# A change to a kernel

A Trainium2 kernel in Tile. Each change is traced through the code before it is run; then its result is given, and at the end why.

## The kernel

This version passes the check below.

~~~python
from contextlib import ExitStack
import concourse.bass as bass
import concourse.tile as tile
from concourse import mybir
from concourse.masks import make_identity
from concourse._compat import with_exitstack
F32 = mybir.dt.float32
F32R = mybir.dt.float32r
BF16 = mybir.dt.bfloat16
I32 = mybir.dt.int32
U16 = mybir.dt.uint16
AF = mybir.ActivationFunctionType
ALU = mybir.AluOpType
AX = mybir.AxisListType
P = 128
HEADS = 8
HD = 32
GROUP = 4
N_KINDS = 4
EPS = 1e-5
SLOPE = 0.2
NEG_INF = -9000000000000000.0
MASKED = -1e30
FLOOR = 1e28
@with_exitstack
def gnn_kernel(
    ctx: ExitStack,
    tc: tile.TileContext,
    x: bass.AP,
    adj: bass.AP,
    wq: bass.AP,
    bq: bass.AP,
    wk: bass.AP,
    bk: bass.AP,
    wv: bass.AP,
    bv: bass.AP,
    wo: bass.AP,
    bo: bass.AP,
    a_0: bass.AP,
    a_1: bass.AP,
    a_2: bass.AP,
    a_3: bass.AP,
    out: bass.AP,
):
    nc = tc.nc
    B, N, D = x.shape
    NT = N // P
    NC = D // P
    SCALE = HD ** (-0.5)
    HALF = 512
    PAIR = 2
    W = PAIR * P
    LAG = NT + 1
    const = ctx.enter_context(tc.tile_pool(name="const", bufs=1))
    graph = ctx.enter_context(tc.tile_pool(name="graph", bufs=2))
    keys = ctx.enter_context(tc.tile_pool(name="keys", bufs=1))
    work = ctx.enter_context(tc.tile_pool(name="work", bufs=2))
    ptp = ctx.enter_context(tc.tile_pool(name="ptp", bufs=4))
    dram = ctx.enter_context(tc.tile_pool(name="dram", bufs=2, space=bass.MemoryType.DRAM))
    small = ctx.enter_context(tc.tile_pool(name="small", bufs=4))
    ps_s = ctx.enter_context(tc.tile_pool(name="ps_s", bufs=1, space=bass.MemoryType.PSUM))
    ps_e = ctx.enter_context(tc.tile_pool(name="ps_e", bufs=2, space=bass.MemoryType.PSUM))
    ps_tr = ctx.enter_context(tc.tile_pool(name="ps_tr", bufs=2, space=bass.MemoryType.PSUM))
    ps_acc = ctx.enter_context(tc.tile_pool(name="ps_acc", bufs=2, space=bass.MemoryType.PSUM))
    ident = const.tile([P, P], F32, name="ident")
    make_identity(nc, ident)
    bq_t = const.tile([P, NC], F32, name="bq_t")
    bk_t = const.tile([P, NC], F32, name="bk_t")
    a_t = const.tile([P, NC, N_KINDS], F32, name="a_t")
    with nc.allow_non_contiguous_dma(reason="a few hundred elements, once"):
        nc.sync.dma_start(out=bq_t, in_=bq.rearrange("(c p) -> p c", p=P))
        nc.sync.dma_start(out=bk_t, in_=bk.rearrange("(c p) -> p c", p=P))
        for k, a in enumerate((a_0, a_1, a_2, a_3)):
            nc.sync.dma_start(out=a_t[:, :, k], in_=a.rearrange("(c p) o -> p (c o)", p=P))
    bv_t = const.tile([P, D], F32, name="bv_t")
    bo_t = const.tile([P, D], F32, name="bo_t")
    nc.sync.dma_start(out=bv_t, in_=bv.partition_broadcast(P))
    nc.sync.dma_start(out=bo_t, in_=bo.partition_broadcast(P))
    def transposed_weight(w, name):
        rows = work.tile([P, NC, D], F32, tag="p", name=f"{name}_rows", bufs=3)
        nc.sync.dma_start(out=rows, in_=w.rearrange("(c p) f -> p c f", p=P))
        wt = const.tile([P, NC, D], F32, name=name)
        tr = ps_tr.tile([P, 4, P], F32, tag="tr", name=f"{name}_tr")
        for fc in range(NC):
            for oc in range(NC):
                nc.tensor.transpose(tr[:, fc * NC + oc, :], rows[:, oc, fc * P : (fc + 1) * P], ident)
        nc.vector.tensor_copy(wt.rearrange("p c f -> p (c f)"), tr.rearrange("p c f -> p (c f)"))
        return wt
    wqT = transposed_weight(wq, "wqT")
    wkT = transposed_weight(wk, "wkT")
    wvT = transposed_weight(wv, "wvT")
    woT = transposed_weight(wo, "woT")
    def norm_of(mv, n, tag):
        g = nc.gpsimd
        shape = [P, n]
        ve = small.tile(shape, F32, tag=f"ve{tag}")
        g.tensor_scalar(ve, mv[:, :, 1], EPS, None, ALU.add)
        half = small.tile(shape, F32, tag=f"half{tag}")
        g.tensor_scalar(half, ve, -0.5, None, ALU.mult)
        first = small.tile(shape, I32, tag=f"first{tag}")
        g.tensor_scalar(first, ve.bitcast(I32), -0.5, float(0x5F3759DF), ALU.mult, ALU.add)
        r = small.tile(shape, F32, tag=f"r{tag}")
        g.tensor_copy(r, first.bitcast(F32))
        for _ in range(4):
            sq = small.tile(shape, F32, tag=f"sq{tag}")
            g.tensor_tensor(sq, r, r, ALU.mult)
            g.tensor_tensor(sq, sq, half, ALU.mult)
            g.tensor_scalar(sq, sq, 1.5, None, ALU.add)
            g.tensor_tensor(r, r, sq, ALU.mult)
        shift = small.tile(shape, F32, tag=f"shift{tag}")
        g.tensor_tensor(shift, mv[:, :, 0], r, ALU.mult)
        g.tensor_scalar(shift, shift, -1.0, None, ALU.mult)
        return r, shift
    def stats_of(xt, mv):
        st = small.tile([P, nc.vector.BN_STATS_DIM], F32, tag="bnst")
        nc.vector.bn_stats(out=st, in_=xt)
        nc.vector.bn_aggr(out=mv, in_=st)
    qds, kds, vs, keysets = {}, {}, {}, {}
    class Pair:
        def __init__(self, b, i):
            self.b, self.i = b, i
            self.cols = slice(i * W, (i + 1) * W)
        def load(self):
            self.x = work.tile([P, PAIR, D], F32, tag="xin")
            nc.sync.dma_start(
                out=self.x, in_=x[self.b, self.cols, :].rearrange("(t p) d -> p t d", p=P)
            )
        def stats(self):
            if self.i == 0:
                b = self.b
                qds[b] = dram.tile([NC, GROUP, 2, HD, N], F32, tag="qd", name=f"qd_{b}")
                kds[b] = dram.tile([NC, GROUP, 2, 2, HD, N], F32, tag="kd", name=f"kd_{b}")
                vs[b] = graph.tile([P, NT, D], F32, tag="v", name=f"v_{b}")
            mv = small.tile([P, PAIR, nc.vector.BN_AGGR_DIM], F32, tag="mv0")
            for t in range(PAIR):
                stats_of(self.x[:, t, :], mv[:, t, :])
            self.norm = norm_of(mv, PAIR, "0")
        def normed(self):
            r, shift = self.norm
            self.h = work.tile([P, PAIR, D], F32, tag="h0", bufs=1)
            for t in range(PAIR):
                nc.scalar.activation(
                    self.h[:, t, :], self.x[:, t, :], AF.Relu,
                    bias=shift[:, t : t + 1], scale=r[:, t : t + 1],
                )
        def turn(self):
            tr = ps_acc.tile([P, NC, PAIR, P], F32, tag="acc", name="trn0")
            for c in range(NC):
                for t in range(PAIR):
                    nc.tensor.transpose(tr[:, c, t, :], self.h[:, t, c * P : (c + 1) * P], ident)
            self.hT = work.tile([P, NC, W], F32, tag="hT")
            nc.scalar.copy(self.hT, tr.rearrange("p c t n -> p c (t n)"))
        def project(self, oc, which):
            wT, bias = ((wkT, bk_t), (wqT, bq_t))[which]
            ps = ps_acc.tile([P, W], F32, tag="acc", name="proj")
            for fc in range(NC):
                nc.tensor.matmul(
                    ps,
                    lhsT=wT[:, fc, oc * P : (oc + 1) * P],
                    rhs=self.hT[:, fc, :],
                    start=(fc == 0),
                    stop=(fc == NC - 1),
                )
            hi = work.tile([P, W], F32R, tag="hi")
            lo = work.tile([P, W], F32R, tag="lo")
            nc.scalar.activation(hi, ps, AF.Identity, bias=bias[:, oc : oc + 1])
            nc.vector.scalar_tensor_tensor(
                lo, ps, bias[:, oc : oc + 1], hi.bitcast(F32), ALU.add, ALU.subtract
            )
            for part, src in enumerate((hi, lo)):
                rows = src.bitcast(F32)
                if which == 0:
                    for twice in range(2):
                        nc.sync.dma_start(out=kds[self.b][oc, :, part, twice, :, self.cols], in_=rows)
                else:
                    nc.sync.dma_start(out=qds[self.b][oc, :, part, :, self.cols], in_=rows)
        def values(self):
            ps = ps_acc.tile([P, PAIR, D], F32, tag="acc", name="vproj")
            for t in range(PAIR):
                for fc in range(NC):
                    nc.tensor.matmul(
                        ps[:, t, :],
                        lhsT=self.hT[:, fc, t * P : (t + 1) * P],
                        rhs=wvT[:, fc, :],
                        start=(fc == 0),
                        stop=(fc == NC - 1),
                    )
            nc.vector.tensor_tensor(
                vs[self.b][:, self.i * PAIR : (self.i + 1) * PAIR, :],
                ps,
                bv_t.unsqueeze(1).to_broadcast([P, PAIR, D]),
                ALU.add,
            )
    def load_key(b, h):
        kt = keys.tile([P, N], F32R, tag=f"k{h}", name=f"k{h}_{b}")
        nc.sync.dma_start(
            out=kt.bitcast(F32),
            in_=kds[b][h // GROUP, h % GROUP].rearrange("l w d n -> (l w d) n"),
        )
        keysets.setdefault(b, {})[h] = kt
    h1s, h1Ts = {}, {}
    class Attend:
        def __init__(self, b, t):
            self.b, self.t = b, t
            self.rows = slice(t * P, (t + 1) * P)
            self.probs, self.turned = {}, {}
        def load(self):
            self.qt = work.tile([P, HEADS, P], F32R, tag="qt")
            for twice in range(2):
                nc.sync.dma_start(
                    out=self.qt[twice * 2 * HD : (twice + 1) * 2 * HD].bitcast(F32),
                    in_=qds[self.b].rearrange("c r l d n -> (l d) (c r) n")[:, :, self.rows],
                )
            self.adj = work.tile([P, N], I32, tag="adj")
            nc.sync.dma_start(out=self.adj, in_=adj[self.b, self.rows, :])
            self.xb = work.tile([P, D], F32, tag="xb")
            nc.sync.dma_start(out=self.xb, in_=x[self.b, self.rows, :])
        def mask(self):
            code = work.tile([P, N], BF16, tag="code0", bufs=1)
            nc.gpsimd.tensor_scalar(code, self.adj, 5.0, -1.0, ALU.min, ALU.max)
            nc.gpsimd.tensor_tensor(self.xb, self.xb, bo_t, ALU.add)
            self.neg = work.tile([P, N], BF16, tag="neg")
            nc.vector.tensor_scalar(self.neg, code, 0.0, MASKED, ALU.is_equal, ALU.mult)
            self.sums = small.tile([P, HEADS], F32, tag="sums")
            self.oT = work.tile([P, NC, P], F32, tag="oT")
        def scores(self, h):
            self.ps = ps_s.tile([P, N], F32, tag="s", name="s")
            for nh in range(N // HALF):
                cols = slice(nh * HALF, (nh + 1) * HALF)
                nc.tensor.matmul(
                    self.ps[:, cols],
                    lhsT=self.qt[:, h, :],
                    rhs=keysets[self.b][h][:, cols],
                    start=True,
                    stop=True,
                )
        def softmax_max(self, h):
            p = work.tile([P, N], F32, tag="p", bufs=3)
            self.nmx = small.tile([P, 1], F32, tag="nmx")
            nc.vector.tensor_tensor_reduce(
                out=p, in0=self.ps, in1=self.neg, scale=-SCALE, scalar=FLOOR,
                op0=ALU.add, op1=ALU.min, accum_out=self.nmx,
            )
            self.probs[h] = p
        def softmax_exp(self, h):
            p = self.probs[h]
            nc.scalar.activation(
                p, p, AF.Exp, bias=self.nmx, scale=-1.0, accum_out=self.sums[:, h : h + 1]
            )
        def turn(self, h, half):
            if half == 0:
                self.turned[h] = ptp.tile([P, NT, P], F32, tag="pT", name="pT")
            turn_half(self.probs[h], self.turned[h], half)
        def reciprocals(self, g):
            rec = small.tile([P, GROUP], F32, tag="rec")
            nc.vector.tensor_scalar(rec, self.sums[:, g * GROUP : (g + 1) * GROUP], 1e-30, None, ALU.max)
            nc.vector.reciprocal(rec, rec)
            wide = work.tile([P, GROUP, HD], F32, tag="wide", bufs=1)
            nc.vector.tensor_copy(wide, rec.unsqueeze(2).to_broadcast([P, GROUP, HD]))
            tr = ps_acc.tile([P, P], F32, tag="acc", name="trr")
            nc.tensor.transpose(tr, wide.rearrange("p g d -> p (g d)"), ident)
            self.recT = work.tile([P, P], F32, tag="recT", bufs=1)
            nc.scalar.copy(self.recT, tr)
        def combine(self, g):
            heads = range(g * GROUP, (g + 1) * GROUP)
            self.o = ps_acc.tile([P, P], F32, tag="acc", name="o")
            for j in range(NT):
                for h in heads:
                    r = slice((h % GROUP) * HD, (h % GROUP + 1) * HD)
                    nc.tensor.matmul(
                        self.o[r, :],
                        lhsT=vs[self.b][:, j, h * HD : (h + 1) * HD],
                        rhs=self.turned[h][:, j, :],
                        start=(j == 0),
                        stop=(j == NT - 1),
                    )
        def combined(self, g):
            nc.vector.tensor_tensor(self.oT[:, g, :], self.o, self.recT, ALU.mult)
        def output(self):
            self.y = ps_acc.tile([P, D], F32, tag="acc", name="y")
            for g in range(NC):
                nc.tensor.matmul(
                    self.y, lhsT=self.oT[:, g, :], rhs=woT[:, g, :], start=(g == 0), stop=(g == NC - 1)
                )
        def residual(self):
            if self.t == 0:
                h1s[self.b] = graph.tile([P, NT, D], F32, tag="h1", name=f"h1_{self.b}")
                h1Ts[self.b] = graph.tile([P, NC, N], F32, tag="h1T", name=f"h1T_{self.b}")
            self.x1 = work.tile([P, D], F32, tag="x1")
            nc.vector.tensor_tensor(self.x1, self.y, self.xb, ALU.add)
            mv = small.tile([P, 1, nc.vector.BN_AGGR_DIM], F32, tag="mv1")
            stats_of(self.x1, mv[:, 0, :])
            self.norm = norm_of(mv, 1, "1")
            if self.t == 0:
                x1ds[self.b] = dram.tile([N, D], F32, tag="x1d", name=f"x1d_{self.b}", bufs=3)
            nc.sync.dma_start(out=x1ds[self.b][self.rows, :], in_=self.x1)
        def normed(self):
            r, shift = self.norm
            nc.scalar.activation(
                h1s[self.b][:, self.t, :], self.x1, AF.Relu, bias=shift[:, 0:1], scale=r[:, 0:1]
            )
        def turn_normed(self):
            tr = ps_acc.tile([P, NC, P], F32, tag="acc", name="trn")
            for c in range(NC):
                nc.tensor.transpose(tr[:, c, :], h1s[self.b][:, self.t, c * P : (c + 1) * P], ident)
            nc.scalar.copy(h1Ts[self.b][:, :, self.rows], tr)
    x1ds = {}
    def turn_half(p, pT, half):
        tr = ps_tr.tile([P, 4, P], F32, tag="tr", name="trp")
        for j in range(4):
            jj = half * 4 + j
            nc.tensor.transpose(tr[:, j, :], p[:, jj * P : (jj + 1) * P], ident)
        nc.scalar.copy(pT[:, half * 4 : half * 4 + 4, :], tr)
    class Edges:
        def __init__(self, b, t):
            self.b, self.t = b, t
            self.rows = slice(t * P, (t + 1) * P)
        def load(self):
            self.adj = work.tile([P, N], I32, tag="adj")
            nc.sync.dma_start(out=self.adj, in_=adj[self.b, self.rows, :])
        def prepare(self):
            self.code = work.tile([P, N], BF16, tag="code1")
            nc.gpsimd.tensor_scalar(self.code, self.adj, 5.0, 0.0, ALU.min, ALU.max)
            self.ha = work.tile([P, NC, N_KINDS, P], F32, tag="ha")
            for c in range(NC):
                nc.gpsimd.tensor_tensor(
                    self.ha[:, c],
                    h1Ts[self.b][:, c, self.rows].unsqueeze(1).to_broadcast([P, N_KINDS, P]),
                    a_t[:, c, :].unsqueeze(2).to_broadcast([P, N_KINDS, P]),
                    ALU.mult,
                )
            self.sel = work.tile([P, N], F32, tag="sel")
            nc.gpsimd.memset(self.sel, NEG_INF)
        def kind(self, k):
            self.is_k = work.tile([P, N], U16, tag="is_k")
            nc.vector.tensor_scalar(self.is_k, self.code, float(k + 1), None, ALU.is_equal)
        def score(self, step, c):
            k, nh = divmod(step, 2)
            cols = slice(nh * HALF, (nh + 1) * HALF)
            if c == 0:
                self.e = ps_e.tile([P, HALF], F32, tag="e", name="e")
            nc.tensor.matmul(
                self.e,
                lhsT=self.ha[:, c, k, :],
                rhs=h1Ts[self.b][:, c, cols],
                start=(c == 0),
                stop=(c == NC - 1),
            )
            if c == NC - 1:
                self.done = (self.e, self.is_k, cols)
        def select(self):
            e, is_k, cols = self.done
            nc.vector.copy_predicated(self.sel[:, cols], is_k[:, cols], e)
        def leak(self):
            self.leaked = work.tile([P, N], F32, tag="leaked", bufs=1)
            nc.vector.scalar_tensor_tensor(
                self.leaked, self.sel, SLOPE, self.sel, ALU.mult, ALU.max
            )
        def softmax_max(self):
            top = small.tile([P, 1], F32, tag="top")
            nc.vector.tensor_reduce(top, self.sel, AX.X, ALU.max, negate=True)
            self.nmx = small.tile([P, 1], F32, tag="nmx1")
            nc.vector.scalar_tensor_tensor(self.nmx, top, SLOPE, top, ALU.mult, ALU.min)
        def softmax_exp(self):
            self.total = small.tile([P, 1], F32, tag="total")
            nc.scalar.activation(
                self.sel, self.leaked, AF.Exp, bias=self.nmx, scale=1.0, accum_out=self.total
            )
            self.x1 = work.tile([P, D], F32, tag="x1b")
            nc.sync.dma_start(out=self.x1, in_=x1ds[self.b][self.rows, :])
        def turn(self, half):
            if half == 0:
                self.pT = ptp.tile([P, NT, P], F32, tag="pT1", name="pT1", bufs=1)
            turn_half(self.sel, self.pT, half)
        def gather(self):
            self.o = ps_acc.tile([P, D], F32, tag="acc", name="o1")
            for j in range(NT):
                nc.tensor.matmul(
                    self.o, lhsT=self.pT[:, j, :], rhs=h1s[self.b][:, j, :],
                    start=(j == 0), stop=(j == NT - 1),
                )
        def store(self):
            rec = small.tile([P, 1], F32, tag="rec1")
            nc.vector.reciprocal(rec, self.total)
            ot = work.tile([P, D], F32, tag="ot")
            nc.vector.scalar_tensor_tensor(ot, self.o, rec, self.x1, ALU.mult, ALU.add)
            nc.sync.dma_start(out=out[self.b, self.rows, :], in_=ot)
    def attend_of(s):
        return Attend(*divmod(s, NT)) if 0 <= s < B * NT else None
    def edges_of(s):
        s -= LAG
        return Edges(*divmod(s, NT)) if 0 <= s < B * NT else None
    N_PAIRS = NT // PAIR
    STEPS = HEADS
    with tc.manual_schedule():
        for i in range(N_PAIRS):
            pair = Pair(0, i)
            pair.load()
            pair.stats()
            pair.normed()
            pair.turn()
            for oc in range(NC):
                for which in range(2):
                    pair.project(oc, which)
            pair.values()
        for h in range(HEADS):
            load_key(0, h)
        was, edge_was = None, None
        now, edge = attend_of(0), None
        now.load()
        now.mask()
        for s in range(B * NT + LAG + 1):
            b, t = divmod(s, NT)
            nxt, edge_nxt = attend_of(s + 1), edges_of(s + 1)
            pair = Pair(b + 1, t - 1) if b + 1 < B and 1 <= t <= N_PAIRS else None
            for h in range(STEPS):
                if now:
                    now.scores(h)
                    if t == NT - 1 and b + 1 < B:
                        load_key(b + 1, h)
                if edge and h % 2 == 0:
                    edge.kind(h // 2)
                if h == 0 and edge_was:
                    edge_was.select()
                if h > 0 and edge:
                    edge.select()
                if h == 1 and was:
                    was.combined(1)
                if now:
                    now.softmax_max(h)
                if h == 0 and edge_was:
                    edge_was.leak()
                if h == 1 and edge_was:
                    edge_was.softmax_max()
                turning = (now, h - 1) if h else (was, HEADS - 1)
                if turning[0]:
                    turning[0].turn(turning[1], 0)
                if edge:
                    edge.score(h, 0)
                if h == 0 and was:
                    was.reciprocals(1)
                if h == 1 and was:
                    was.output()
                if h == 3 and edge_was:
                    edge_was.turn(1)
                if h == 4 and now:
                    now.reciprocals(0)
                if h == 5 and was:
                    was.turn_normed()
                if pair and h == 4:
                    pair.turn()
                if pair and h == 6:
                    pair.project(0, 1)
                if pair and h == 7:
                    pair.project(1, 1)
                if turning[0]:
                    turning[0].turn(turning[1], 1)
                if now:
                    now.softmax_exp(h)
                if edge:
                    edge.score(h, 1)
                if h == 1 and edge_was:
                    edge_was.softmax_exp()
                if h == 0 and was:
                    was.combine(1)
                if h == 2 and edge_was:
                    edge_was.turn(0)
                if h == 3 and edge_was:
                    edge_was.gather()
                if h == 4 and now:
                    now.combine(0)
                if h == 4 and was:
                    was.normed()
                if pair and h == 5:
                    pair.project(0, 0)
                if pair and h == 6:
                    pair.project(1, 0)
                if pair and h == 7:
                    pair.values()
                if h == 2 and was:
                    was.residual()
                if h == 4 and edge_was:
                    edge_was.store()
                if h == 5 and now:
                    now.combined(0)
                if pair and h == 0:
                    pair.load()
                if pair and h == 1:
                    pair.stats()
                if pair and h == 3:
                    pair.normed()
                if h == 2:
                    if nxt:
                        nxt.load()
                    if edge_nxt:
                        edge_nxt.load()
                if h == 6 and nxt:
                    nxt.mask()
                if h == 6 and edge_nxt:
                    edge_nxt.prepare()
            was, now = now, nxt
            edge_was, edge = edge, edge_nxt
_INS = [
    "x", "adj",
    "L0_gnn_Wq", "L0_gnn_bq", "L0_gnn_Wk", "L0_gnn_bk", "L0_gnn_Wv", "L0_gnn_bv", "L0_gnn_Wo", "L0_gnn_bo",
    "L1_gnn_a_0", "L1_gnn_a_1", "L1_gnn_a_2", "L1_gnn_a_3",
]
def kernel(**inputs):
    import numpy as np
    import concourse.bacc as bacc
    from concourse.bass_utils import run_bass_kernel_spmd
    nc = bacc.Bacc("TRN2", target_bir_lowering=False, num_devices=1)
    arrays, args = {}, []
    for name in _INS:
        a = np.ascontiguousarray(inputs[name])
        arrays[f"in_{name}"] = a
        args.append(nc.dram_tensor(f"in_{name}", a.shape, mybir.dt.from_np(a.dtype), kind="ExternalInput").ap())
    shape = inputs["x"].shape
    args.append(nc.dram_tensor("out_0", shape, F32, kind="ExternalOutput").ap())
    with tile.TileContext(nc) as tc:
        gnn_kernel(tc, *args)
    r = run_bass_kernel_spmd(nc, [arrays], core_ids=[0])
    return r.results[0]["out_0"]
~~~

## The check

Each version is built for the chip and then run in the instruction-level simulator with its race detector on. The run must end, and the outputs must be finite and agree with the reference within bounds. A version can fail by a data race, a semaphore race, a deadlock, NaN or inf, wrong values, a read of memory that it has not written, or a refusal by the build. The simulator fills memory that was never written with NaN and refuses most reads of bytes that still belong to an earlier tile. Tile gives a tile its slot at its first write; tiles of one tag take their slots in the order in which the code first writes them, while other ready work may be reordered; a deadlock over slots is found when the kernel is built. The race detector takes semaphore waits and drains, with what follows from them, as order. Queue order serves between TensorE's matmuls and transposes, except in the row-tile case below; on another engine it does not order a compute instruction's write after an earlier compute instruction's read, whatever the distance. It also counts as data races, when nothing orders them, two engines on one PSUM bank and 32-partition quadrant, reads included; two matmuls from different row tiles of one tiling mode into one bank and quadrant; and two Pool instructions in which different Q7 cores both read or both write the same 16 partitions, the cores being counted from each operand's start partition. A wait on an engine's compute instruction covers its earlier compute instructions. Most reads of SBUF or PSUM bytes last written under another tensor's name are refused, padding included.

## Change 1, to the kernel above

~~~diff
--- before.py
+++ after.py
@@ -48,9 +48,8 @@
     NC = D // P
     SCALE = HD ** (-0.5)
     HALF = 512
-    PAIR = 2
-    W = PAIR * P
     LAG = NT + 1
+    LEAD = NT + 1
     const = ctx.enter_context(tc.tile_pool(name="const", bufs=1))
     graph = ctx.enter_context(tc.tile_pool(name="graph", bufs=2))
     keys = ctx.enter_context(tc.tile_pool(name="keys", bufs=1))
@@ -101,7 +100,7 @@
         g.tensor_scalar(first, ve.bitcast(I32), -0.5, float(0x5F3759DF), ALU.mult, ALU.add)
         r = small.tile(shape, F32, tag=f"r{tag}")
         g.tensor_copy(r, first.bitcast(F32))
-        for _ in range(4):
+        for _ in range(3):
             sq = small.tile(shape, F32, tag=f"sq{tag}")
             g.tensor_tensor(sq, r, r, ALU.mult)
             g.tensor_tensor(sq, sq, half, ALU.mult)
@@ -116,43 +115,52 @@
         nc.vector.bn_stats(out=st, in_=xt)
         nc.vector.bn_aggr(out=mv, in_=st)
     qds, kds, vs, keysets = {}, {}, {}, {}
-    class Pair:
-        def __init__(self, b, i):
-            self.b, self.i = b, i
-            self.cols = slice(i * W, (i + 1) * W)
+    class Piece:
+        def __init__(self, b, first, n=1):
+            self.b, self.first, self.n = b, first, n
+            self.cols = slice(first * P, (first + n) * P)
+            self.tags = ("xin", "h0", "hT", "hi", "lo") if n == 1 else ("sel", "p", "ha", "qt", "adj")
+        def buffer(self, i, shape, dtype=F32, bufs=2):
+            return work.tile(shape, dtype, tag=self.tags[i], name=self.tags[i], bufs=bufs)
         def load(self):
-            self.x = work.tile([P, PAIR, D], F32, tag="xin")
+            self.x = self.buffer(0, [P, self.n, D])
             nc.sync.dma_start(
                 out=self.x, in_=x[self.b, self.cols, :].rearrange("(t p) d -> p t d", p=P)
             )
         def stats(self):
-            if self.i == 0:
-                b = self.b
-                qds[b] = dram.tile([NC, GROUP, 2, HD, N], F32, tag="qd", name=f"qd_{b}")
-                kds[b] = dram.tile([NC, GROUP, 2, 2, HD, N], F32, tag="kd", name=f"kd_{b}")
-                vs[b] = graph.tile([P, NT, D], F32, tag="v", name=f"v_{b}")
-            mv = small.tile([P, PAIR, nc.vector.BN_AGGR_DIM], F32, tag="mv0")
-            for t in range(PAIR):
+            mv = small.tile([P, self.n, nc.vector.BN_AGGR_DIM], F32, tag=f"mv0{self.n}")
+            for t in range(self.n):
                 stats_of(self.x[:, t, :], mv[:, t, :])
-            self.norm = norm_of(mv, PAIR, "0")
+            self.norm = norm_of(mv, self.n, f"0{self.n}")
         def normed(self):
             r, shift = self.norm
-            self.h = work.tile([P, PAIR, D], F32, tag="h0", bufs=1)
-            for t in range(PAIR):
+            self.h = self.buffer(1, [P, self.n, D], bufs=2 if self.n == 1 else 3)
+            for t in range(self.n):
                 nc.scalar.activation(
                     self.h[:, t, :], self.x[:, t, :], AF.Relu,
                     bias=shift[:, t : t + 1], scale=r[:, t : t + 1],
                 )
         def turn(self):
-            tr = ps_acc.tile([P, NC, PAIR, P], F32, tag="acc", name="trn0")
+            self.hT = self.buffer(2, [P, NC, self.n * P])
             for c in range(NC):
-                for t in range(PAIR):
-                    nc.tensor.transpose(tr[:, c, t, :], self.h[:, t, c * P : (c + 1) * P], ident)
-            self.hT = work.tile([P, NC, W], F32, tag="hT")
-            nc.scalar.copy(self.hT, tr.rearrange("p c t n -> p c (t n)"))
-        def project(self, oc, which):
+                if c == 0 or self.n > 1:
+                    tr = ps_acc.tile([P, NC if self.n == 1 else self.n, P], F32, tag="acc", name="trn0")
+                for t in range(self.n):
+                    nc.tensor.transpose(
+                        tr[:, c if self.n == 1 else t, :], self.h[:, t, c * P : (c + 1) * P], ident
+                    )
+                if self.n > 1:
+                    nc.scalar.copy(self.hT[:, c, :], tr.rearrange("p t n -> p (t n)"))
+            if self.n == 1:
+                nc.scalar.copy(self.hT, tr)
+        def project(self, which, oc):
             wT, bias = ((wkT, bk_t), (wqT, bq_t))[which]
-            ps = ps_acc.tile([P, W], F32, tag="acc", name="proj")
+            b, w = self.b, self.n * P
+            if b not in kds:
+                kds[b] = dram.tile([NC, GROUP, 2, 2, HD, N], F32, tag="kd", name=f"kd_{b}")
+            if b not in qds and which == 1:
+                qds[b] = dram.tile([NC, GROUP, 2, HD, N], F32, tag="qd", name=f"qd_{b}")
+            ps = ps_acc.tile([P, w], F32, tag="acc", name="proj")
             for fc in range(NC):
                 nc.tensor.matmul(
                     ps,
@@ -161,8 +169,9 @@
                     start=(fc == 0),
                     stop=(fc == NC - 1),
                 )
-            hi = work.tile([P, W], F32R, tag="hi")
-            lo = work.tile([P, W], F32R, tag="lo")
+            bufs = 4 if self.n == 1 else 2
+            hi = self.buffer(3, [P, w], F32R, bufs)
+            lo = self.buffer(4, [P, w], F32R, bufs)
             nc.scalar.activation(hi, ps, AF.Identity, bias=bias[:, oc : oc + 1])
             nc.vector.scalar_tensor_tensor(
                 lo, ps, bias[:, oc : oc + 1], hi.bitcast(F32), ALU.add, ALU.subtract
@@ -171,26 +180,24 @@
                 rows = src.bitcast(F32)
                 if which == 0:
                     for twice in range(2):
-                        nc.sync.dma_start(out=kds[self.b][oc, :, part, twice, :, self.cols], in_=rows)
+                        nc.sync.dma_start(out=kds[b][oc, :, part, twice, :, self.cols], in_=rows)
                 else:
-                    nc.sync.dma_start(out=qds[self.b][oc, :, part, :, self.cols], in_=rows)
+                    nc.sync.dma_start(out=qds[b][oc, :, part, :, self.cols], in_=rows)
         def values(self):
-            ps = ps_acc.tile([P, PAIR, D], F32, tag="acc", name="vproj")
-            for t in range(PAIR):
+            b = self.b
+            if b not in vs:
+                vs[b] = graph.tile([P, NT, D], F32, tag="v", name=f"v_{b}")
+            for t in range(self.n):
+                ps = ps_acc.tile([P, D], F32, tag="acc", name="vproj")
                 for fc in range(NC):
                     nc.tensor.matmul(
-                        ps[:, t, :],
+                        ps,
                         lhsT=self.hT[:, fc, t * P : (t + 1) * P],
                         rhs=wvT[:, fc, :],
                         start=(fc == 0),
                         stop=(fc == NC - 1),
                     )
-            nc.vector.tensor_tensor(
-                vs[self.b][:, self.i * PAIR : (self.i + 1) * PAIR, :],
-                ps,
-                bv_t.unsqueeze(1).to_broadcast([P, PAIR, D]),
-                ALU.add,
-            )
+                nc.vector.tensor_tensor(vs[b][:, self.first + t, :], ps, bv_t, ALU.add)
     def load_key(b, h):
         kt = keys.tile([P, N], F32R, tag=f"k{h}", name=f"k{h}_{b}")
         nc.sync.dma_start(
@@ -204,13 +211,14 @@
             self.b, self.t = b, t
             self.rows = slice(t * P, (t + 1) * P)
             self.probs, self.turned = {}, {}
-        def load(self):
+        def load_queries(self):
             self.qt = work.tile([P, HEADS, P], F32R, tag="qt")
             for twice in range(2):
                 nc.sync.dma_start(
                     out=self.qt[twice * 2 * HD : (twice + 1) * 2 * HD].bitcast(F32),
                     in_=qds[self.b].rearrange("c r l d n -> (l d) (c r) n")[:, :, self.rows],
                 )
+        def load(self):
             self.adj = work.tile([P, N], I32, tag="adj")
             nc.sync.dma_start(out=self.adj, in_=adj[self.b, self.rows, :])
             self.xb = work.tile([P, D], F32, tag="xb")
@@ -255,8 +263,10 @@
             rec = small.tile([P, GROUP], F32, tag="rec")
             nc.vector.tensor_scalar(rec, self.sums[:, g * GROUP : (g + 1) * GROUP], 1e-30, None, ALU.max)
             nc.vector.reciprocal(rec, rec)
-            wide = work.tile([P, GROUP, HD], F32, tag="wide", bufs=1)
-            nc.vector.tensor_copy(wide, rec.unsqueeze(2).to_broadcast([P, GROUP, HD]))
+            self.wide = work.tile([P, GROUP, HD], F32, tag="wide", bufs=1)
+            nc.vector.tensor_copy(self.wide, rec.unsqueeze(2).to_broadcast([P, GROUP, HD]))
+        def turn_reciprocals(self):
+            wide = self.wide
             tr = ps_acc.tile([P, P], F32, tag="acc", name="trr")
             nc.tensor.transpose(tr, wide.rearrange("p g d -> p (g d)"), ident)
             self.recT = work.tile([P, P], F32, tag="recT", bufs=1)
@@ -372,9 +382,10 @@
             if half == 0:
                 self.pT = ptp.tile([P, NT, P], F32, tag="pT1", name="pT1", bufs=1)
             turn_half(self.sel, self.pT, half)
-        def gather(self):
-            self.o = ps_acc.tile([P, D], F32, tag="acc", name="o1")
-            for j in range(NT):
+        def gather(self, half):
+            if half == 0:
+                self.o = ps_acc.tile([P, D], F32, tag="acc", name="o1")
+            for j in range(half * NT // 2, (half + 1) * NT // 2):
                 nc.tensor.matmul(
                     self.o, lhsT=self.pT[:, j, :], rhs=h1s[self.b][:, j, :],
                     start=(j == 0), stop=(j == NT - 1),
@@ -390,34 +401,42 @@
     def edges_of(s):
         s -= LAG
         return Edges(*divmod(s, NT)) if 0 <= s < B * NT else None
-    N_PAIRS = NT // PAIR
-    STEPS = HEADS
+    def piece_of(s):
+        s += LEAD
+        return Piece(*divmod(s, NT)) if s < B * NT else None
     with tc.manual_schedule():
-        for i in range(N_PAIRS):
-            pair = Pair(0, i)
-            pair.load()
-            pair.stats()
-            pair.normed()
-            pair.turn()
-            for oc in range(NC):
-                for which in range(2):
-                    pair.project(oc, which)
-            pair.values()
+        first = [Piece(0, 0, 4), Piece(0, 4, 4), Piece(1, 0)]
+        for piece in first:
+            piece.load()
+        for piece in first:
+            piece.stats()
+            piece.normed()
+        for piece in first:
+            piece.turn()
+            for which in range(2):
+                for oc in range(NC):
+                    piece.project(which, oc)
+            piece.values()
+        now, edge, piece = attend_of(0), None, piece_of(0)
+        now.load_queries()
         for h in range(HEADS):
             load_key(0, h)
-        was, edge_was = None, None
-        now, edge = attend_of(0), None
         now.load()
         now.mask()
+        piece.load()
+        was, edge_was, piece_was = None, None, None
         for s in range(B * NT + LAG + 1):
             b, t = divmod(s, NT)
-            nxt, edge_nxt = attend_of(s + 1), edges_of(s + 1)
-            pair = Pair(b + 1, t - 1) if b + 1 < B and 1 <= t <= N_PAIRS else None
-            for h in range(STEPS):
+            nxt, edge_nxt, piece_nxt = attend_of(s + 1), edges_of(s + 1), piece_of(s + 1)
+            for h in range(HEADS):
                 if now:
                     now.scores(h)
                     if t == NT - 1 and b + 1 < B:
                         load_key(b + 1, h)
+                if h == 0 and was:
+                    was.reciprocals(1)
+                if h == 4 and now:
+                    now.reciprocals(0)
                 if edge and h % 2 == 0:
                     edge.kind(h // 2)
                 if h == 0 and edge_was:
@@ -426,80 +445,84 @@
                     edge.select()
                 if h == 1 and was:
                     was.combined(1)
+                if h == 5 and now:
+                    now.combined(0)
                 if now:
                     now.softmax_max(h)
+                turning, th = (now, h - 1) if h else (was, HEADS - 1)
+                if turning:
+                    turning.turn(th, 0)
+                if edge:
+                    edge.score(h, 0)
+                if h == 0 and was:
+                    was.turn_reciprocals()
+                if h == 1 and was:
+                    was.output()
+                if h == 2 and piece_was:
+                    piece_was.project(1, 1)
+                if h == 3 and edge_was:
+                    edge_was.turn(0)
+                if h == 4 and now:
+                    now.turn_reciprocals()
+                if h == 5 and edge_was:
+                    edge_was.gather(0)
+                if h == 6 and edge_was:
+                    edge_was.gather(1)
+                if h == 7 and piece:
+                    piece.project(0, 0)
+                if turning:
+                    turning.turn(th, 1)
+                if now:
+                    now.softmax_exp(h)
+                if edge:
+                    edge.score(h, 1)
+                if h == 0 and was:
+                    was.combine(1)
+                if h == 1 and piece_was:
+                    piece_was.project(1, 0)
+                if h == 2 and piece_was:
+                    piece_was.values()
+                if h == 3 and edge_was:
+                    edge_was.turn(1)
+                if h == 4 and now:
+                    now.combine(0)
+                if h == 5 and was:
+                    was.turn_normed()
+                if h == 6 and piece:
+                    piece.turn()
+                if h == 7 and piece:
+                    piece.project(0, 1)
                 if h == 0 and edge_was:
                     edge_was.leak()
                 if h == 1 and edge_was:
                     edge_was.softmax_max()
-                turning = (now, h - 1) if h else (was, HEADS - 1)
-                if turning[0]:
-                    turning[0].turn(turning[1], 0)
-                if edge:
-                    edge.score(h, 0)
-                if h == 0 and was:
-                    was.reciprocals(1)
-                if h == 1 and was:
-                    was.output()
-                if h == 3 and edge_was:
-                    edge_was.turn(1)
-                if h == 4 and now:
-                    now.reciprocals(0)
-                if h == 5 and was:
-                    was.turn_normed()
-                if pair and h == 4:
-                    pair.turn()
-                if pair and h == 6:
-                    pair.project(0, 1)
-                if pair and h == 7:
-                    pair.project(1, 1)
-                if turning[0]:
-                    turning[0].turn(turning[1], 1)
-                if now:
-                    now.softmax_exp(h)
-                if edge:
-                    edge.score(h, 1)
-                if h == 1 and edge_was:
                     edge_was.softmax_exp()
-                if h == 0 and was:
-                    was.combine(1)
-                if h == 2 and edge_was:
-                    edge_was.turn(0)
-                if h == 3 and edge_was:
-                    edge_was.gather()
-                if h == 4 and now:
-                    now.combine(0)
+                if h == 2 and was:
+                    was.residual()
+                if h == 3 and piece:
+                    piece.stats()
                 if h == 4 and was:
                     was.normed()
-                if pair and h == 5:
-                    pair.project(0, 0)
-                if pair and h == 6:
-                    pair.project(1, 0)
-                if pair and h == 7:
-                    pair.values()
-                if h == 2 and was:
-                    was.residual()
-                if h == 4 and edge_was:
+                if h == 5 and piece:
+                    piece.normed()
+                if h == 7 and edge_was:
                     edge_was.store()
-                if h == 5 and now:
-                    now.combined(0)
-                if pair and h == 0:
-                    pair.load()
-                if pair and h == 1:
-                    pair.stats()
-                if pair and h == 3:
-                    pair.normed()
                 if h == 2:
                     if nxt:
                         nxt.load()
                     if edge_nxt:
                         edge_nxt.load()
+                    if piece_nxt:
+                        piece_nxt.load()
+                if h == 5 and nxt:
+                    nxt.load_queries()
                 if h == 6 and nxt:
                     nxt.mask()
                 if h == 6 and edge_nxt:
                     edge_nxt.prepare()
             was, now = now, nxt
             edge_was, edge = edge, edge_nxt
+            piece_was, piece = piece, piece_nxt
 _INS = [
     "x", "adj",
     "L0_gnn_Wq", "L0_gnn_bq", "L0_gnn_Wk", "L0_gnn_bk", "L0_gnn_Wv", "L0_gnn_bv", "L0_gnn_Wo", "L0_gnn_bo",
~~~

### Trace

1. Hunks, in order.
- Constants: `PAIR` and `W` go, `LEAD = NT + 1` is added.
- `norm_of`: Newton trips go from 4 to 3.
- `Pair` becomes `Piece`. n=1 uses tags xin/h0/hT/hi/lo; n=4 borrows sel/p/ha/qt/adj. The PSUM "acc" shapes change, and `qd`, `kd` and `v` are created lazily.
- `Attend.load` is split, with `load_queries` for `qt`.
- `reciprocals` is split; `turn_reciprocals` holds the "acc" transpose and `recT`.
- `gather` is split into halves of j.
- Prologue: three pieces, then queries, keys and loads.
- Main loop: calls move between values of h; `piece_was` is added.

2. Shapes. `turn_half` covers 2×4 blocks, so NT=8 and N=1024. Four `tr` blocks hold NC×NC, so NC=2 and D=256. B is not printed; `Piece(1, 0)` needs B≥2.

3. Newton trips. The bit-trick start is off by about 3.4%. One trip gives about 1.7e-3, two about 4.5e-6, and three fall below fp32 rounding. Three trips suffice.

4. Do the borrowed tags fit? `sel` holds 4096 B and x [P,4,256] F32 is 4096. `p` is 4096 and h is 4096, with bufs=3 on both. `ha` is 2·4·128·4 = 4096 and hT is 2·512·4 = 4096. `qt` and `adj` are 4096, and hi and lo take 2048. Buffer counts match. The later tiles write their whole area before reading: the two DMAs of `load_queries` cover partitions 0-63 and 64-127, and `memset(self.sel, NEG_INF)` covers sel. The n=1 tags do not grow: xin and hT halve, h0 is 2×1024, hi and lo are 4×512 each. Closed.

5. Does every projection precede its load? `piece_of(s)` is index s+9. Piece(b+1,7) is `piece` at s=8b+6, and its keys go out at h=7. `load_key(b+1,h)` runs at s=8b+7, later. Its queries go out at s=8b+7, h=1 and h=2; `nxt.load_queries()` runs at h=5 of that s. Its values are written at h=2, and first used by `combine(0)` at s=8b+8, h=4. In the prologue, batch 0 is whole before `now.load_queries()`, and Piece(1,0) precedes Piece(1,1)=`piece_of(0)`. No missing write.

6. Order for `kd`, `qd` and the two slots of `v`. kds[2] is first written at s=7, h=7; kds[0] was read in the prologue. qds[2] starts at s=8, h=1; qds[0] was last read at s=6, h=5. vs[2] starts at s=8, h=2; vs[0] is last read by `was.combine(1)` at s=8, h=0. All these last reads come earlier.

7. PSUM. ps_s takes 2 banks, and ps_e, ps_tr and ps_acc take 2 each, 8 in all. Could "acc" need a third slot?
- h=0: trr is copied out, then `o` lives until `combined(1)` at h=1.
- h=1-2: `y` lives until `residual`; beside it each proj and vproj is evacuated in its own call.
- h=4: trr, then `o` until h=5 `combined(0)`, which precedes `gather(0)`.
- h=5-7: `o1` lives until `store`; trn, trn0 and the projs pass one at a time.
At most two are live. The old loop kept `o` across trn and proj before `combined(0)`, so slots come from a free pool rather than strict rotation. Closed.

8. Split reciprocals. `wide` (bufs=1) is written early in h=0 or h=4 and read later in the same h. `sums[0:4]` is complete after `softmax_exp(3)`, before h=4. `recT` is read at h=5 and h=1, before its next write. Closed.

9. Edge buffers. `leak` at h=0 still follows the last `select`. `softmax_exp` at h=1 follows `softmax_max`. Both turns are at h=3, and gathers at h=5 and h=6 still precede the next `pT1` at h=3 of the next s. sel's two slots: the h=6 `prepare` comes after the h=3 turns. `total` and `x1b` survive to `store` at h=7. The halves of gather keep start at j=0 and stop at j=7, and no other matmul writes its bank while o1 is live. Closed.

10. The later gather also lengthens the life of `h1s`: `graph` has bufs=2 and tag "h1". `h1s[self.b]` is requested in `residual` for t=0, but the slot comes at its first write, in `normed`. Attend(b+2,0) is `now` at s=8b+16 and `was` at s=8b+17, so `if h == 4 and was: was.normed()` first writes h1s[b+2] there. Edges(b,7) has index 8b+7, so it is `edge` at s=8b+16 and `edge_was` at s=8b+17. With b=0 both meet at s=17.

11. Old order at s=17: `edge_was.gather()` at h=3 reads h1s[0] for the last time; `was.normed()` at h=4 then takes that slot. New order: `normed` at h=4 needs a slot while h1s[0] is still due to be read by `gather(0)` at h=5 and `gather(1)` at h=6, and h1s[1] is live, since its edges start at s=17. Neither of the two slots is free.

12. Can the gather run ahead? `gather(1)` sits in TensorE order after `turn_normed` of h=5, which transposes `h1s[2]` and so waits on `normed`. It also sits after `turn(5,0)` at h=6, which needs `softmax_exp(5)`, placed behind `normed` on ScalarE. The Trainium skill's PSUM page states that ScalarE's queue is strict FIFO and matmuls run in program order. So normed → slot release → gather(1) → turn_normed → normed is a cycle when the written order is kept, which `tc.manual_schedule()` indicates. Free reordering could hoist the gather, but nothing printed promises it.

13. h1T: h1Ts[2] is first written at s=17, h=5; h1Ts[0] was last read by `score` at s=16, h=7. Closed. `x1d`: x1ds[0] is read at s=17, h=1; closed.

14. The cycle needs B≥3. B is not printed. The `bufs=3` of x1d and loops written for any batch suggest more than two; with B=2 no h1s[2] exists and no fault was found.

15. Weighing: the projections, queries, PSUM and borrowed slots close. The one finding is the "h1" slot at s=17, requested before its old tile's last read. It would be met while the build assigns slots, before any simulation. The forecast is a deadlock, with B=2 or a reordering scheduler as the escape.

Verdict before the run: it deadlocks (chance of passing: 20 in 100).

### Result

The version deadlocked.

~~~text
DeadlockException: Deadlock detected!
Tile h1_2_7760 (needed by I-7939, InstActivation from kernel.py::309) is waiting for a slot of tag 'h1' of pool 'graph' (bufs=2); all of that tag's slots are held by h1_0_887, h1_1_4005.
If the tiles on a line above must be live at the same time, raise bufs= for their tag or give some of them another tag.
  line 543, in kernel: with tile.TileContext(nc) as tc:
~~~

## Trying a fix

Steps 10 to 12 found this fault: the message's h1_2 is h1s[2], requested by the activation in `normed`, while h1_0 and h1_1 hold both slots of tag "h1" in `graph`. The repair must place `normed` after `gather(1)` and `turn_normed` after `normed`; this keeps the split gather and needs no more SBUF.

~~~diff
--- before.py
+++ after.py
@@ -487,5 +487,5 @@
                 if h == 4 and now:
                     now.combine(0)
-                if h == 5 and was:
+                if h == 7 and was:
                     was.turn_normed()
                 if h == 6 and piece:
@@ -502,5 +502,5 @@
                 if h == 3 and piece:
                     piece.stats()
-                if h == 4 and was:
+                if h == 6 and was:
                     was.normed()
                 if h == 5 and piece:
~~~

At s=17 `gather(1)` at h=6 now precedes `normed`, so h1s[0] can release its slot. `turn_normed` at h=7 still precedes the first `score` that reads its columns of h1T; `prepare` at s=8b+8 reads only rows of t=0. In "acc", `o1` holds one slot while trn0, the projections and trn pass through the other. `x1` and the norm tiles outlive the move. The main risk is a second fault hidden by the build's early stop. Chance of passing: 88 in 100.

The patched version passed the check.

The run confirms that `normed` after `gather(1)` breaks the cycle and that no second fault was hidden; the patched version was not run on a chip. The patch cures the fault and gives up two steps of slack: for t=7, `turn_normed` at h=7 now stands two steps, not four, before the `score` at h=1 of the next s that first reads its columns. "The repair must place `normed` after `gather(1)`" is too strong: a third "h1" slot, if it fits, would do too.

## Why change 1 failed

The rule comes from the check's text: a tile gets its slot at its first write, so that write must not stand ahead of the last read of the tile whose slot it needs, when that read also waits behind it. That the written engine order is kept follows from `manual_schedule()` only as a likely reading; the runs agree with it. Before the change, `gather()` at h=3 preceded `normed` at h=4, so the last read did not wait behind that write.

On a chip. The build stops while the instructions are being ordered, so no program exists and nothing reaches a chip.

The trace in hindsight. The forecast of the trace was right. Steps 10 to 12 decided it, and their counts hold.

Two doubts are settled. Step 14 left B open; the tile `h1_2` shows that a third batch exists. Step 12 left a hoisted gather possible; the build did not do it. Step 12's reading of `manual_schedule()` and step 7's remark that slots come from a free pool were inferences about the builder rather than printed rules. The pass of the patched version, with the rest of the change in place, fits the steps that closed the projections, the borrowed tags and PSUM.

To carry over. When calls are moved between steps of a manually scheduled pipeline, find for each multi-batch tile the trip at which its next first write meets the last read of the tile whose slot it takes, and check that the read is still written earlier or, where it is not, that it does not wait behind that write.
